# A change to a kernel

A Trainium2 kernel in raw Bass. Each change is traced through the code before it is run; then its result is given, and at the end why.

## The inputs

From the reference program:

~~~python
kernel_name = 'mk_conv_preact_d4_conv_nchw16_r2_c6fa05'
~~~

The reference program's inputs, by name, type and shape:

~~~text
x: float32 [8, 16, 112, 112]
L0_conv_w_qkv: float32 [48, 16]
L0_conv_w_proj: float32 [16, 16]
L0_conv_b_proj: float32 [16]
L0_conv_rel_pos_h: float32 [7, 1]
L0_conv_rel_pos_w: float32 [7, 1]
L1_conv_weight: float32 [16, 144]
L2_conv_W: float32 [4, 4, 48, 48, 3, 3]
L2_conv_b: float32 [4, 4, 48]
L3_conv_weight_int8: float32 [16, 16, 3, 3]
L3_conv_scale_weight: float32 [16]
L3_conv_bias: float32 [16]
~~~

## The kernel

This version passes the check below. Parts that the changes do not touch are left out, as marked.

~~~python
import numpy as np
import concourse.bass as bass
from concourse import mybir
from contextlib import ExitStack
FP32 = mybir.dt.float32
BF16 = mybir.dt.bfloat16
ALU = mybir.AluOpType
ACT = mybir.ActivationFunctionType
AX = mybir.AxisListType
B, CH, H, W = 8, 16, 112, 112
PW = 4
WPX = PW * PW
BLK = 8
BROWS = H // 4
XW = W // 2
BP = BLK * CH
WROWS = BROWS // PW
CHUNK = PW * XW
NWIN = XW // PW
SUBS = 2
SW = NWIN // SUBS
NSUB = WROWS * SUBS
G = H // 2
HG = G // 2
XP = W + 2
EPS = 1e-5
COLS, ROWS = 4, 4
RIGHT, UP, DOWN = 0, 1, 2
NQ = 4
QG = G // NQ
QX = W // NQ
QN = QG * QX
# ... lines 33 to 45 left out
INPUT = ("input", 2)
# ... lines 47 to 78 left out
def count_halos():
    n = {}
    need = {}
    def wrote(m, what, key):
        n[key] = n.get(key, 0) + n_dmas(key)
        need[m, what] = [(key, n[key])]
    for m in range(-1, B):
        if m < B - 1:
            wrote(m, "conv1", INPUT)
            wrote(m, "input", INPUT)
        for (cell, late) in body_of(m):
            need[m, cell] = [(key, n[key]) for key in in_places(*cell)]
# ... lines 91 to 96 left out
def halo_values(m, what):
    if isinstance(m, int):
        return [(key, 16 * v) for key, v in HALOS[m, what]]
    got = []
    for (key, v), (_, v1) in zip(HALOS[0, what], HALOS[1, what]):
        for j in range(B - 2):
            assert (key, v + j * (v1 - v)) in HALOS[j, what]
        got.append((key, m * (16 * (v1 - v)) + 16 * v))
    return got
PE_FIRST = {0: [("qkv", 0, 0), ("conv1", 0, 0), ("conv1", 1, 0), ("mean2", 0, 0), ("var2", 0, 0), ("qkv", 1, 0)],
            5: [("proj", 0, 0), ("qkv", 2, 0)], 12: [("proj", 1, 0), ("qkv", 3, 0)],
            19: [("proj", 2, 0), ("qkv", 4, 0)], 26: [("proj", 3, 0), ("qkv", 5, 0)],
            30: [("proj", 4, 0), ("qkv", 6, 0)], 35: [("proj", 5, 0)], 40: [("proj", 6, 0)],
            41: [("mean1", 0, 0)], 42: [("var1", 0, 0), ("mean0", 0, 1)], 43: [("var0", 0, 1)],
            45: [("qkv", 0, 1)], 46: [("conv1", 0, 1)], 47: [("conv1", 1, 1)], 48: [("mean2", 0, 1)],
            49: [("var2", 0, 1)]}
PE_MID = {2: [("qkv", 1, 0)], 7: [("proj", 0, 0), ("qkv", 2, 0)], 12: [("proj", 1, 0), ("qkv", 3, 0)],
          27: [("proj", 2, 0), ("qkv", 4, 0)], 44: [("proj", 3, 0), ("qkv", 5, 0)],
          49: [("proj", 4, 0), ("qkv", 6, 0)], 54: [("proj", 5, 0)], 59: [("proj", 6, 0)], 60: [("mean1", 0, 0)],
          61: [("var1", 0, 0), ("mean0", 0, 1)], 62: [("var0", 0, 1)], 64: [("qkv", 0, 1)],
          65: [("conv1", 0, 1)], 66: [("conv1", 1, 1)], 67: [("mean2", 0, 1), ("var2", 0, 1)]}
PE_BEFORE = {2: [("qkv", 1, 0)], 7: [("proj", 0, 0), ("qkv", 2, 0)], 12: [("proj", 1, 0), ("qkv", 3, 0)],
             27: [("proj", 2, 0), ("qkv", 4, 0)], 44: [("proj", 3, 0), ("qkv", 5, 0)],
# ... lines 120 to 126 stand in the diff
             33: [("exp", 12, 0)], 35: [("exp", 13, 0)], 45: [("qkv", 0, 1)], 46: [("exp", 0, 1)]}
ACT_MID = {2: [("qkv", 1, 0), ("exp", 1, 0)], 5: [("exp", 2, 0)], 7: [("qkv", 2, 0), ("exp", 3, 0)],
           9: [("exp", 4, 0)], 12: [("qkv", 3, 0), ("exp", 5, 0)], 19: [("exp", 6, 0)], 26: [("qkv", 4, 0)],
           27: [("exp", 7, 0)], 38: [("exp", 8, 0)], 44: [("qkv", 5, 0), ("exp", 9, 0)], 47: [("exp", 10, 0)],
           49: [("qkv", 6, 0), ("exp", 11, 0)], 51: [("exp", 12, 0)], 54: [("exp", 13, 0)], 64: [("qkv", 0, 1)],
           65: [("exp", 0, 1)]}
ACT_BEFORE = {2: [("qkv", 1, 0), ("exp", 1, 0)], 5: [("exp", 2, 0)], 7: [("qkv", 2, 0), ("exp", 3, 0)],
              9: [("exp", 4, 0)], 12: [("qkv", 3, 0), ("exp", 5, 0)], 19: [("exp", 6, 0)], 26: [("qkv", 4, 0)],
              27: [("exp", 7, 0)], 38: [("exp", 8, 0)], 44: [("qkv", 5, 0), ("exp", 9, 0)], 47: [("exp", 10, 0)],
              49: [("qkv", 6, 0), ("exp", 11, 0)], 51: [("exp", 12, 0)], 54: [("exp", 13, 0)]}
SP_FIRST = {1: [("xb", 1), ("input", 0)], 30: [("xa", 2)], 44: [("conv1", 1)], 47: [("xb", 2)],
            49: [("input", 1)]}
SP_MID = {35: [("x3", -1)], 48: [("xa", 2)], 63: [("conv1", 1)], 66: [("xb", 2)], 67: [("input", 1)]}
# ... lines 140 to 143 left out
def shared_in(m):
    return {-1: SHARED_FIRST, B - 2: SHARED_LATE, B - 1: SHARED_LAST}.get(m, SHARED_MID) if isinstance(m, int) else SHARED_MID
def n_shared(m, end):
    return sum(cell in shared_in(m) for cell, _, _ in units_in(m)[:end])
def vec_value(m, k):
    ahead, per = n_shared(-1, NF), sum(cell in SHARED_MID for cell, _, _ in UNITS)
    if not isinstance(m, int):
# ... lines 151 to 154 left out
def sides(m, first, mid, before, late={}, last={}):
    return {-1: first, B - 3: before, B - 2: late, B - 1: last}.get(m, mid) if isinstance(m, int) else mid
# ... lines 157 to 164 left out
def conv_block(nc, x, wqkv, wproj, bproj, rel_bias, w1, wc, bc, w3, sw3, b3, g_all, ident, out):
    ctx = ExitStack()
    with ctx:
        def sb(name, shape, dt=FP32):
            return ctx.enter_context(nc.sbuf_tensor(name, shape, dt))
        def sem(name):
            return ctx.enter_context(nc.semaphore(name))
        x3_dram = nc.dram_tensor("x3_scratch", [B, 128, QG * W], FP32, kind="Internal").ap()
        prm_dram = nc.dram_tensor("prm_scratch", [2, B * 2 * CH], FP32, kind="Internal").ap()
        amax_dram = nc.dram_tensor("amax_scratch", [128], FP32, kind="Internal").ap()
        P = [sb(f"pair{r}", [128, G, XP]) for r in range(ROWS)]
        S = [sb(f"half{k}", [128, HG, XP]) for k in range(3)]
        X2 = sb("stream2", [128, QG, W])
        X1 = sb("stream1", [128, QG, W])
        w_all = sb("w_cells", [128, W_ALL])
        w_c1 = sb("w_conv1", [128, 3 * 32])
        b_cell = sb("b_cells", [128, 3 * len(CELLS)])
        wq_sb = sb("w_qkv_sb", [BP, 3, BP])
        wp_sb = sb("w_proj_sb", [BP, 2, 2, 128])
        bp_sb = sb("b_proj_sb", [BP, 1])
        relb = sb("rel_bias_sb", [BP, WPX * WPX])
        ga = sb("g_all_sb", [128, 128])
        minus_half = sb("minus_half", [128, B])
        XA = sb("x_block", [BP, BROWS * XW])
        XB = sb("stream0", [128, QG, W])
        QKV = sb("qkv", [BP, 2, 3, CHUNK])
        E = sb("scores", [BP, 2, SW, WPX * WPX])
        mx = sb("score_max", [BP, SW * WPX])
        den = sb("softmax_sum", [BP, SW * WPX])
        att = sb("att", [BP, 3, CHUNK])
        st0 = sb("stats0", [BP, NQ, 6])
        st1 = sb("stats1", [BP, NQ, 6])
        st2 = sb("stats2", [128, NQ, 6])
        st3 = sb("stats3", [128, NQ, 6])
        mv0 = sb("meanvar0", [BP, 2])
        mv1 = sb("meanvar1", [BP, 2])
        mv2 = sb("meanvar2", [128, 2])
        cur3 = sb("meanvar3", [128, 4])
        all3 = sb("meanvar3_all", [128, 4, B])
        nm0 = sb("norm0", [BP, 4])
        nm1 = sb("norm1", [128, 4])
# ... lines 206 to 211 stand in the diff
        scF = sb("scale_last", [128, 8])
        swF = sb("sw_last", [128, 2])
        conv_ps = ctx.enter_context(nc.psum_tensor("conv_banks", [128, 4, 512], FP32))
        side_ps = ctx.enter_context(nc.psum_tensor("side_banks", [128, 3, 512], FP32))
        stat_ps = ctx.enter_context(nc.psum_tensor("stat_bank", [128, 512], FP32))
        relw = E[:, 0, 0, :]
        def stat(k):
            return stat_ps[:, CHUNK + 16 * k:CHUNK + 16 * (k + 1)]
        proj_ps = stat_ps[:, 0:CHUNK]
        E_LEN = SW * WPX * WPX
        spare = [P[r][:].rearrange("p g x -> p (g x)") for r in range(2)]
        first_chunk_E = [E[:].rearrange("p s w a -> p (s w a)").rearrange("p (b n) -> p b n", b=WPX)] + [
            spare[r][0:BP, 0:2 * E_LEN].rearrange("p (b n) -> p b n", b=WPX) for r in range(2)]
# ... lines 225 to 230 stand in the diff
        def row_max(m):
            return m[:].unsqueeze(2).to_broadcast([BP, SW * WPX, WPX])
        def first_sum(kind, k):
            return conv_ps[0:BP, 2 * (kind == "num") + k % 2, 0:CHUNK]
        flat = [t[:].rearrange("p g x -> p (g x)") for t in (*P, *S)]
        XF = [flat[t][:, 0:G * W] for t in range(2)]
        VF = flat[2]
        Q = [flat[3].bitcast(BF16)[:, t * G * XP:(t + 1) * G * XP].rearrange("p (g x) -> p g x", g=G)
             for t in range(2)]
        QH = [flat[4 + t].bitcast(BF16).rearrange("p (g x) -> p g x", g=G) for t in range(2)]
        w3f = w_all[:, 0:6 * 128]
        w3b = w_all[:, 6 * 128:9 * 128].bitcast(BF16)
        amaxF = w_all[:, 9 * 128:10 * 128]
# ... lines 244 to 249 stand in the diff
        w_in = sem("w_in")
        conv_done = sem("conv_done")
        relu_done = sem("relu_done")
        vec_relu_done = sem("vec_relu_done")
        added = sem("added")
        finished = sem("finished")
# ... lines 256 to 264 left out
        norm_sems = [{n: sem(f"{n}{k}") for n in ("meanvar_ready", "mean_done", "spread_ready",
# ... lines 266 to 273 left out
        first_chain = sem("first_chain")
# ... lines 275 to 278 left out
        proj_done = sem("proj_done")
        x1_ready = sem("x1_ready")
        c_ready = sem("c_ready")
        x3_stored = sem("x3_stored")
        halo = {("pair", r, g): sem(f"halo_{r}_{g}") for r in range(ROWS) for g in range(2)}
        halo[INPUT] = sem("halo_input")
        halo |= {("half", k): sem(f"halo_half{k}") for k in range(3)}
# ... lines 286 to 302 left out
        def wait_halos(eng, m, what, kinds=("pair", "half", "input")):
            for key, value in halo_values(m, what):
                if key[0] in kinds:
                    eng.wait_ge(halo[key], value)
        def unit_banks(k):
            return 2 * (k % 2)
        def unit_operands(k, cell, o, u, quarters):
            n = unit_banks(k)
            bias = 3 * CELLS.index(cell) + o
            key = out_place(*cell, o)
            far = has_single(*cell)
            for q in quarters:
                at = slice(32 * q, 32 * q + 32)
                top = BG * (q // 2)
                cols = slice(1 + BX * (q % 2), 1 + BX * (q % 2 + 1))
                b_ap = b_cell[at, bias:bias + 1]
                if key[0] == "half" and far:
                    for h in range(2):
                        yield (S[key[1]][64 * h:64 * h + 32, QG * u + top:QG * u + top + BG, cols],
                               conv_ps[at, n + h, 0:QN].rearrange("p (g j) -> p g j", j=BX), b_ap)
                    continue
                if key[0] == "half":
                    dst = S[key[1]][64 * u:64 * u + 32, :, cols].rearrange("p (b g) j -> p b g j", b=2
                                                                           )[:, :, top:top + BG]
                else:
                    own = P[key[1]][32 * key[2]:32 * key[2] + 32, :, cols]
                    if far:
                        dst = own.rearrange("p (b g) j -> p b g j", b=2)[:, :, QG * u + top:QG * u + top + BG]
# ... lines 331 to 343 stand in the diff
            def load_x(i):
                if not (isinstance(i, int) and i == 0):
                    sp.wait_ge(xn_ready, i * WROWS)
                for h in range(2):
                    for g in range(NQ):
                        at = 64 * h + 16 * g
                        sp.dma_start(XA[at:at + 16].rearrange("p (y w) -> p y w", w=XW),
                                     x[i][:, BROWS * g:BROWS * (g + 1), XW * h:XW * (h + 1)]).then_inc(x_in, 16)
            def load_xb(i):
                if not (isinstance(i, int) and i == 0):
                    sp.wait_ge(added1, i * NQ)
                for q in range(NQ):
                    for r in range(2):
                        at = 32 * q + 16 * r
                        sp.dma_start(XB[at:at + 16], x[i].rearrange("c (q g r) w -> q r c g w", q=NQ, r=2)[q, r]
                                     ).then_inc(xb_in, 16)
            def send_pair(key):
                T, own, s = P[key[1]], 32 * key[2], halo[key]
                at = 64 + own
                sp.dma_start(T[at:at + 16, 1:G], T[own + 16:own + 32, 0:G - 1]).then_inc(s, 16)
# ... lines 364 to 370 stand in the diff
                    load_xb(i)
                elif kind == "xa":
                    load_x(i)
                elif kind == "conv1":
                    send_input(i, 0)
                elif kind == "input":
                    send_input(i, 1)
                elif kind == "x3":
                    store_x3(i)
                elif kind == "last":
                    sp.wait_ge(conv_done, NS - 4)
                    sp.sem_inc(sp_held, 1)
                    sp.wait_ge(x3_stored, (B - 1) * 16)
                    load_last(0, 0, 4)
                    load_last(1, 4, B - 1)
            def store_x3(i):
                sp.wait_ge(finished, i + 1)
                sp.dma_start(x3_dram[i], X2[:].rearrange("p g w -> p (g w)")).then_inc(x3_stored, 16)
            def load_last(t, first, end):
                for i in range(first, end):
                    o = 32 * (i % 4)
                    sp.dma_start(XF[t][o:o + 32].rearrange("p (q n) -> p q n", q=NQ),
                                 x3_dram[i].rearrange("(q p) n -> p q n", q=NQ)).then_inc(xf_in[t], 16)
            def body(m):
                for k, (cell, o, u) in enumerate(units_in(m)):
                    for kind, d in sides(m, SP_FIRST, SP_MID, SP_BEFORE, SP_LATE, SP_LAST).get(k, []):
                        side_step(m, kind, d)
                    if u == 1 and cell != LAST:
                        sp.wait_ge(relu_done, unit_base(m) + k + 1)
                        if cell in shared_in(m):
                            sp.sem_inc(sp_held, 1)
                            sp.wait_ge(vec_relu_done, vec_value(m, k))
                        key = out_place(*cell, o)
                        send_half(sp, key) if key[0] == "half" else send_pair(key)
            load_x(0)
            for dst, src in ((ga[:], g_all), (wq_sb[:], wqkv), (relb[:], rel_bias[0].partition_broadcast(BP)),
# ... lines 407 to 409 left out
                sp.dma_start(dst, src).then_inc(consts_in, 16)
            sp.dma_start(w_all[:], wc).then_inc(w_in, 16)
            load_xb(0)
            load_x(1)
            sp.wait_ge(zeroed, N_ZERO)
# ... lines 415 to 421 left out
            sp.wait_ge(conv_done, NS)
            sp.dma_start(w3f, w3).then_inc(w3_in, 16)
            store_x3(B - 1)
            sp.wait_ge(x3_stored, B * 16)
            load_last(1, B - 1, B)
            sp.wait_ge(amax_ready, 1)
            for k in range(2):
                sp.dma_start(prm_dram[k].rearrange("(p b) -> p b", p=32), nm3[0:32, 2 + k, :]).then_inc(prm_out, 16)
            sp.dma_start(amax_dram.rearrange("(p b) -> p b", p=128), amx[:]).then_inc(prm_out, 16)
            sp.wait_ge(prm_out, 48)
            sp.dma_start(amaxF, amax_dram.partition_broadcast(128)).then_inc(prm_in, 16)
# ... lines 433 to 437 left out
            for t in range(2):
                for h in range(2):
                    sp.wait_ge(q_ready, t * NQ + (HG // 14 + 1 if h == 0 else NQ))
# ... lines 441 to 447 left out
            for t in range(2):
                for h in range(2):
                    sp.wait_ge(summed, t * 14 + 7 * (h + 1))
# ... lines 451 to 457 left out
            sp.wait_ge(out_stored, 2 * 2 * 8 * 16)
        @block.gpsimd
        def _(pool):
            pool.memset(minus_half[:], -0.5).then_inc(half_set, 1)
            pool.wait_ge(half_set, 1)
# ... lines 463 to 467 left out
            def rstd(i, k, nm, n):
                p = nm.shape[0]
                s = norm_sems[k]
                pool.wait_ge(s["base_ready"], i + 1)
                nc.gpsimd.tensor_tensor(nm[:, 2], nm[:, 1], minus_half[0:p, 0:n],
                                        ALU.pow).then_inc(s["rstd_done"], 1)
            def rstd_of(i, k):
                rstd(i, k, (nm0, nm1, nm2)[k][:].rearrange("p (k n) -> p k n", n=1), 1)
            rstd_of(0, 0)
            n = 0
            for T in (P[2], P[3], *S, P[0], P[1]):
                rows = T.shape[1]
                if T is P[0]:
                    pool.wait_ge(first_num_done, WROWS)
                    pool.wait_ge(att_ready, NSUB)
                n = clear(T[:, :, 0:XP:XP - 1], zeroed, n)
                for at, g in (((32, 0), (96, rows - 1)) if rows == HG else
                              ((64, 0), (96, 0), (64, rows - 1), (96, rows - 1))):
                    n = clear(T[at:at + 32, g, 1:XP - 1], zeroed, n)
# ... lines 487 to 499 left out
            for t in range(2):
                for T in (Q[t], QH[t]):
                    n = clear(T[:, :, 0:XP:XP - 1], q_zeroed, n)
                for g in (0, G - 1):
                    n = clear(QH[t][:, g, 1:XP - 1], q_zeroed, n)
            pool.wait_ge(q_zeroed, n)
# ... lines 506 to 514 stand in the diff
                            act.wait_ge(first_weighted, k - 1)
                    else:
                        act.wait_ge(att_ready, i * NSUB + SUBS * max(k - 1, 0))
                    nc.scalar.activation(QKV[:, k % 2], side_ps[0:BP, :, 0:CHUNK], ACT.Copy
                                         ).then_inc(qkv_ready, 1)
                else:
                    act.wait_ge(scores_ready, i * NSUB + k + 1)
                    e = first_E(k) if isinstance(m, int) and m == -2 else E[:, k % 2]
                    nc.scalar.activation(e, e, ACT.Exp).then_inc(exp_done, 1)
            def empty(m, k, cell, o, u):
                act.wait_ge(conv_done, unit_base(m) + k + (2 if cell == LAST and u == 0 else 1))
                if (cell, o, u) == ((0, 3), RIGHT, 0) and not (isinstance(m, int) and m < 0):
                    act.wait_ge(added, m + 1)
                if cell == LAST:
# ... lines 529 to 531 left out
                    src = conv_ps[:, n:n + 2, 0:QN].rearrange("p b (g j) -> p b g j", j=QX)
                    nc.scalar.activation(dst, src, ACT.Relu, bias=b_cell[:, bias:bias + 1]).then_inc(relu_done, 1)
                    return
                for dst, src, b_ap in unit_operands(k, cell, o, u, range(2 if cell in shared_in(m) else NQ)):
                    done = nc.scalar.activation(dst, src, ACT.Relu, bias=b_ap)
                done.then_inc(relu_done, 1)
            def body(m):
                for k, (cell, o, u) in enumerate(units_in(m)):
# ... lines 540 to 545 stand in the diff
            for k in range(WROWS):
                for s in range(SUBS):
                    side_step(-2, "exp", SUBS * k + s)
# ... lines 549 to 554 stand in the diff
            body(B - 3)
            body(B - 2)
            body(B - 1)
            act.wait_ge(scales_ready, 1)
            for t in range(2):
                act.wait_ge(xf_in[t], 4 * 16)
                for c in range(NQ):
# ... lines 562 to 571 left out
        def _(pe):
            def mean_step(i, k, mv, gmat, p, n=1):
                s = norm_sems[k]
                pe.wait_ge(s["meanvar_ready"], i + 1)
                nc.tensor.matmul(stat(k)[0:p, 0:n], gmat, mv[:, 0:n], start=True, stop=True).then_inc(s["mean_done"], 1)
            def var_step(i, k, mv, gmat, p, n=1):
                s = norm_sems[k]
# ... lines 579 to 581 left out
            def conv1(i, attending, half):
                if half == 0:
                    wait_halos(pe, i - 1, "conv1")
                    pe.wait_ge(qkv_ready, (i + 1) * WROWS + attending)
                else:
                    pe.wait_ge(added1, i * NQ + 1)
                pe.sem_inc(pe_held, 1)
                a, b = 2 * half, 2 * half + 1
                for xs in ((a, b), (b, a)):
                    for kx in range(3):
                        for s in range(NQ):
                            at = slice(64 * (s // 2), 64 * (s // 2) + 64)
# ... lines 594 to 598 left out
            def side_step(m, kind, k):
                i = m + 2
                if kind == "mean0":
                    if not (isinstance(i, int) and i == 0):
                        pe.wait_ge(norm_sems[1]["spread_ready"], i)
                        pe.sem_inc(pe_held, 1)
                    mean_step(i, 0, mv0, ga[:], BP)
                elif kind == "var0":
                    if not (isinstance(i, int) and i == 0):
                        pe.wait_ge(norm_sems[1]["base_ready"], i)
# ... lines 609 to 620 left out
                elif kind == "qkv":
                    pe.wait_ge(xn_ready, i * WROWS + k + 1)
                    pe.wait_ge(qkv_ready, i * WROWS + k)
                    if k and not (isinstance(m, int) and m == -2):
                        pe.wait_ge(added1, (m + 2) * NQ)
# ... lines 626 to 630 left out
                else:
                    pe.wait_ge(att_ready, i * NSUB + SUBS * (k + 1))
                    if not (isinstance(i, int) and i == 0 and k == 0):
                        pe.wait_ge(x1_ready, i * WROWS + k)
# ... lines 635 to 640 left out
            def conv_unit(m, k, cell, o, u, first):
# ... lines 642 to 649 left out
                if cell == LAST:
                    for kx in range(3):
                        w = w_all[:, W_PAIR[cell, o] + 32 * kx:W_PAIR[cell, o] + 32 * kx + 32]
                        for b in range(2):
                            at = QX * (2 * u + b) + kx
# ... lines 655 to 671 left out
                if single and (first or not has_pair(*cell)):
                    pe.sem_inc(pe_held, 1)
                T = S[single_place(*cell)[1]] if single else None
                for kx in range(3) if single else []:
                    at = W_SINGLE[cell, o] + 32 * kx
                    for q in range(NQ):
                        for h in range(2):
                            rows = slice(64 * h, 64 * h + 64)
                            done = nc.tensor.matmul(conv_ps[32 * q:32 * q + 32, n + h, 0:QN], w_all[rows, at:at + 32],
                                                    T[rows, QG * u + BG * (q // 2):QG * u + BG * (q // 2 + 1),
# ... lines 682 to 684 left out
            def body(m):
                seen = None
                for k, (cell, o, u) in enumerate(units_in(m)):
                    for kind, j, d in sides(m, PE_FIRST, PE_MID, PE_BEFORE).get(k, []):
                        side_step(m + d, kind, j)
# ... lines 690 to 694 left out
            def first_sums(kind, k, done_sem):
                e = first_chunk_E[k % 3]
                for b in range(WPX):
                    done = nc.tensor.matmul(first_sum(kind, k), eye, e[:, b], start=b == 0, stop=b == WPX - 1)
                done.then_inc(done_sem, 1)
            def first_num(k):
                pe.wait_ge(first_weighted, k + 1)
                if k >= 2:
                    pe.wait_ge(att_ready, SUBS * (k - 1))
                first_sums("num", k, first_num_done)
            side_step(-2, "mean0", 0)
            side_step(-2, "var0", 0)
# ... lines 707 to 713 stand in the diff
                pe.wait_ge(exp_done, SUBS * (k + 1))
                if k >= 2:
                    pe.wait_ge(att_ready, SUBS * (k - 1))
# ... lines 717 to 724 stand in the diff
            side_step(-1, "mean0", 0)
            side_step(-1, "var0", 0)
            pe.wait_ge(zeroed, N_ZERO)
            pe.wait_ge(w_in, 16)
            body(-1)
            with pe.Fori(0, B - 3) as m:
# ... lines 731 to 740 left out
            for s in range(28):
                t, g = s // 14, 4 * (s % 14)
                if g % HG == 0:
                    pe.wait_ge(q_halo[t][g // HG], 8 * 16)
                if s >= 4:
                    pe.wait_ge(summed, s - 4 + 1)
                for q in range(6):
                    T, dx = (Q, QH)[q // 3][t], q % 3
                    done = nc.tensor.matmul(conv_ps[:, s % 4, 0:4 * W], w3b[:, q * 128:(q + 1) * 128],
                                            T[:, g:g + 4, dx:dx + W], start=q == 0, stop=q == 5)
                done.then_inc(conv3_done, 1)
        @block.vector
        def _(dve):
            class Chain:
# ... lines 755 to 758 left out
                def inc(self, ins):
                    self.n += 1
                    return ins.then_inc(self.s, 1)
                def wait(self):
                    dve.wait_ge(self.s, self.i * self.per + self.n)
                def hold(self):
                    self.wait()
                    dve.sem_inc(held, 1)
# ... lines 767 to 770 left out
            first = Chain(first_chain, 0)
            main_ = Chain(main_chain, MAIN_CHAIN)
            last = Chain(last_chain, 0)
            def centre(i, k, ch, mv, dev, n=1):
                s = norm_sems[k]
# ... lines 776 to 778 left out
                ch.wait()
                ch.inc(nc.vector.tensor_tensor(dev, dev, dev, ALU.mult))
                ch.wait()
                nc.vector.tensor_tensor(mv[:, n:2 * n], mv[:, n:2 * n], dev, ALU.add).then_inc(s["spread_ready"], 1)
            def spread(i, k, ch, nm, n=1):
                s = norm_sems[k]
# ... lines 785 to 790 left out
                ch.wait()
                nc.vector.scalar_tensor_tensor(nm[:, 3 * n:4 * n], nm[:, 0:n], -1.0, nm[:, 2 * n:3 * n],
                                               ALU.mult, ALU.mult).then_inc(s["norm_ready"], 1)
            def norm(i, k, ch, mv, dev, nm, n=1):
                centre(i, k, ch, mv, dev, n)
                spread(i, k, ch, nm, n)
            def block_stats(k, rows, st, mv, ch):
                for c in range(NQ):
                    ch.inc(nc.vector.bn_stats(st[:, c, :], rows[:, c * QN:(c + 1) * QN]))
                ch.hold()
                nc.vector.bn_aggr(mv[:], st[:].rearrange("p c k -> p (c k)")).then_inc(norm_sems[k]["meanvar_ready"], 1)
            def normalise_chunk(i, k):
                if k == 0:
                    dve.wait_ge(norm_sems[0]["norm_ready"], i + 1)
                    dve.sem_inc(held, 1)
                dve.wait_ge(proj_done, i * WROWS + max(k - 2, 0))
                nc.vector.tensor_scalar(att[:, k % 3], XA[:, k * CHUNK:(k + 1) * CHUNK], nm0[:, 2:3], nm0[:, 3:4],
                                        ALU.mult, ALU.add).then_inc(xn_ready, 1)
            def normalise_stream(n, nm, i, last_read=None):
                X = (XB, X1)[n - 1]
                dve.wait_ge(norm_sems[n]["norm_ready"], i + 1)
                if n == 1 and last_read is not None:
                    dve.sem_inc(held, 1)
                    dve.wait_ge(conv_done, last_read)
                for q in range(NQ):
                    at = slice(32 * q, 32 * q + 32)
                    h, lo = q // 2, QG * (q % 2)
                    nc.vector.tensor_scalar(S[INPUT[1]][64 * h:64 * h + 32, lo:lo + QG, 1:W + 1], X[at], nm[at, 2:3],
                                            nm[at, 3:4], ALU.mult, ALU.add).then_inc(c_ready, 1)
# ... lines 820 to 827 left out
            def products(i, j, ch, e):
                k, s = divmod(j, SUBS)
                if s == 0:
                    dve.wait_ge(qkv_ready, i * WROWS + k + 1)
                lo, hi = s * SW * WPX, (s + 1) * SW * WPX
                shape = [BP, SW, WPX, WPX]
                q = QKV[:, k % 2, 0, lo:hi].rearrange("p (w a) -> p w a", a=WPX).unsqueeze(3).to_broadcast(shape)
                key = QKV[:, k % 2, 1, lo:hi].rearrange("p (w a) -> p w a", a=WPX).unsqueeze(2).to_broadcast(shape)
                e4 = e.rearrange("p w (a b) -> p w a b", a=WPX)
                ch.inc(nc.vector.tensor_tensor(e4, q, key, ALU.mult))
                ch.wait()
                ch.inc(nc.vector.tensor_tensor(e, e, relb[:].unsqueeze(1).to_broadcast([BP, SW, WPX * WPX]), ALU.add))
                ch.wait()
            def scores(i, j, ch, e, m):
# ... lines 842 to 845 left out
                ch.wait()
                nc.vector.tensor_tensor(ea, ea, row_max(m), ALU.subtract).then_inc(scores_ready, 1)
            def weigh(i, j):
# ... lines 849 to 857 left out
                side.wait()
                side.inc(nc.vector.tensor_tensor(e4, e4, v, ALU.mult))
                side.inc(nc.vector.reciprocal(den[:], den[:]))
                side.wait()
                side.inc(nc.vector.tensor_reduce(mx[:], ea, AX.X, ALU.add))
                side.wait()
                nc.vector.tensor_tensor(att[:, k % 3, lo:hi], mx[:], den[:], ALU.mult).then_inc(att_ready, 1)
            def residual(i, k):
                dve.wait_ge(proj_done, i * WROWS + k + 1)
                if k == 0:
                    dve.sem_inc(held, 1)
                    dve.wait_ge(xb_in, (i + 1) * N_LOAD * 16)
                rows = XB[:].rearrange("p g w -> p (g w)")[:, k * CHUNK:(k + 1) * CHUNK]
                nc.vector.scalar_tensor_tensor(rows, proj_ps, bp_sb[:, 0:1], rows, ALU.add, ALU.add
                                               ).then_inc(x1_ready, 1)
            def stream_stats(ch, X, st):
                rows = X[:].rearrange("p g w -> p (g w)")
                for c in range(NQ):
                    ch.inc(nc.vector.bn_stats(st[:, c, :], rows[:, c * QN:(c + 1) * QN]))
            def first_normalise(k):
                if k == 0:
                    dve.wait_ge(norm_sems[0]["norm_ready"], 1)
# ... lines 880 to 882 left out
                nc.vector.tensor_scalar(first_xn[k % 2], XA[:, k * CHUNK:(k + 1) * CHUNK], nm0[:, 2:3], nm0[:, 3:4],
                                        ALU.mult, ALU.add).then_inc(xn_ready, 1)
            def first_scores(k):
                if k >= 3:
                    dve.wait_ge(first_num_done, k - 2)
                dve.wait_ge(qkv_ready, k + 1)
                for s in range(SUBS):
                    j = SUBS * k + s
                    e = first_E(j)
                    lo, hi = s * SW * WPX, (s + 1) * SW * WPX
# ... lines 893 to 906 stand in the diff
            def first_weigh(k):
                e4 = first_chunk_E[k % 3].rearrange("p b (w a) -> p b w a", a=WPX)
                v = QKV[:, k % 2, 2, :].rearrange("p (w b) -> p b w", b=WPX).unsqueeze(3).to_broadcast(
                    [BP, WPX, SUBS * SW, WPX])
                dve.wait_ge(first_den_done, k + 1)
                nc.vector.tensor_tensor(e4, e4, v, ALU.mult).then_inc(first_weighted, 1)
            def first_divide(k):
                if k:
                    dve.wait_ge(att_ready, SUBS * k)
                dve.wait_ge(first_den_done, k + 1)
                first.inc(nc.vector.reciprocal(first_den, first_sum("den", k)))
                dve.wait_ge(first_num_done, k + 1)
                first.wait()
                if k >= 3:
                    dve.wait_ge(proj_done, k - 2)
                nc.vector.tensor_tensor(att[:, k % 3], first_sum("num", k), first_den, ALU.mult
                                        ).then_inc(att_ready, SUBS)
            def first_attention():
                first.start(0)
                dve.wait_ge(x_in, N_LOAD * 16)
                block_stats(0, XA[:], st0, mv0, first)
                norm(0, 0, first, mv0, nm0[:, 3:4], nm0)
# ... lines 929 to 931 left out
                for k in range(WROWS):
                    if k + 2 < WROWS:
                        first_normalise(k + 2)
                    if k + 1 < WROWS:
                        first_scores(k + 1)
                    first_weigh(k)
                    if k >= 1:
# ... lines 939 to 947 stand in the diff
                block_stats(1, XB[:].rearrange("p g w -> p (g w)"), st1, mv1, ch)
                if more:
                    dve.wait_ge(x_in, (i + 2) * N_LOAD * 16)
                    block_stats(0, XA[:], st0, mv0, ch)
                centre(i, 1, ch, mv1, dev1[:])
                if more:
                    centre(i + 1, 0, ch, mv0, nm0[:, 3:4])
                spread(i, 1, ch, nm1)
                if more:
                    spread(i + 1, 0, ch, nm0)
                normalise_stream(1, nm1, i, last_read)
                if more:
                    normalise_chunk(i + 1, 0)
            def add_conv1(i):
                second.start(i)
                for xq in range(NQ):
                    dve.wait_ge(conv1_done, i * 2 + xq // 2 + 1)
                    cols = slice(QX * xq, QX * (xq + 1))
                    src = side_ps[:, xq % 3, 0:QN].rearrange("p (g j) -> p g j", j=QX)
                    nc.vector.tensor_tensor(X1[:, :, cols], src, XB[:, :, cols], ALU.add).then_inc(added1, 1)
                dve.wait_ge(added1, (i + 1) * NQ)
                stream_stats(second, X1, st2)
                second.hold()
                nc.vector.bn_aggr(mv2[:], st2[:].rearrange("p c k -> p (c k)")
                                  ).then_inc(norm_sems[2]["meanvar_ready"], 1)
                norm(i, 2, second, mv2, nm2[:, 3:4], nm2)
                normalise_stream(2, nm2, i)
                second.end()
            def finish(m, i):
# ... lines 977 to 980 left out
                nc.vector.tensor_tensor(X2[:], P[3][:, 1:1 + QG, 1:W + 1], X2[:], ALU.add).then_inc(added, 1)
# ... lines 982 to 985 left out
                nc.vector.tensor_reduce(cur3[:, 3:4], rows, AX.X, ALU.min).then_inc(finished, 1)
                main_.hold()
                main_.inc(nc.vector.bn_aggr(cur3[:, 0:2], st3[:].rearrange("p c k -> p (c k)")))
                main_.wait()
# ... lines 990 to 996 left out
            def body(m):
# ... lines 998 to 1011 left out
                scores(i, 0, side, E[:, 0], mx)
                add_conv1(m + 1)
                for j in range(NSUB):
                    if j % SUBS == 0 and j // SUBS + 1 < WROWS:
                        normalise_chunk(i, j // SUBS + 1)
                    if j + 1 < NSUB:
                        scores(i, j + 1, side, E[:, (j + 1) % 2], mx)
# ... lines 1019 to 1029 left out
                    if j == 9:
                        move_stream(m + 1)
                    if j > SUBS and j % SUBS == 1:
                        residual(i, j // SUBS - 1)
                last_read = unit_base(m) + 1 + units_in(m).index(((1, 1), RIGHT, 1))
                more = not (isinstance(m, int) and m == B - 3)
                turn(i, side, last_read, more)
# ... lines 1037 to 1044 stand in the diff
                body(m)
            body(B - 3)
            body(B - 2)
            body(B - 1)
            dve.wait_ge(main_chain, B * MAIN_CHAIN)
            last.start(0)
            f3 = all3[:].rearrange("p k b -> p (k b)")
            n3 = nm3[:].rearrange("p k b -> p (k b)")
            nc.vector.tensor_copy(nm3[:, 0, :], all3[:, 0, :]).then_inc(norm_sems[3]["meanvar_ready"], 1)
            norm(0, 3, last, f3[:, 0:2 * B], ext[:, 1, :], n3, B)
            dve.wait_ge(norm_sems[3]["norm_ready"], 1)
            rstd3, shift3 = nm3[:, 2, :], nm3[:, 3, :]
            for k in range(2):
                last.inc(nc.vector.tensor_tensor(ext[:, k, :], all3[:, 2 + k, :], rstd3, ALU.mult))
            last.wait()
            for k in range(2):
                last.inc(nc.vector.tensor_tensor(ext[:, k, :], ext[:, k, :], shift3, ALU.add))
            last.wait()
            last.inc(nc.vector.scalar_tensor_tensor(ext[:, 0, :], ext[:, 1, :], -1.0, ext[:, 0, :], ALU.mult, ALU.max))
            last.wait()
            nc.vector.tensor_reduce(amx[:], ext[:, 0, :], AX.X, ALU.max).then_inc(amax_ready, 1)
# ... lines 1066 to 1069 left out
            last.inc(nc.vector.tensor_reduce(scF[:, 0:1], amaxF, AX.X, ALU.max))
            last.wait()
            last.inc(nc.vector.tensor_scalar(scF[:, 0:1], scF[:, 0:1], 2.0 ** -7, None, ALU.mult))
            last.wait()
            last.inc(nc.vector.reciprocal(scF[:, 1:2], scF[:, 0:1]))
            last.inc(nc.vector.tensor_tensor(scF[:, 6:7], scF[:, 0:1], swF[:, 0:1], ALU.mult))
            last.wait()
            last.inc(nc.vector.tensor_scalar(scF[:, 2:4], prmF[:, 0, :], scF[:, 1:2], None, ALU.mult))
            last.inc(nc.vector.tensor_scalar(scF[:, 4:6], prmF[:, 1, :], scF[:, 1:2], None, ALU.mult))
            last.wait()
            nc.vector.tensor_copy(scF[:, 7:8], scF[:, 6:7]).then_inc(scales_ready, 1)
            dve.wait_ge(q_zeroed, N_QZERO)
            for t in range(2):
                for c in range(NQ):
                    v = VF[:, c * 14 * W:(c + 1) * 14 * W]
                    dve.wait_ge(v_ready, t * NQ + c + 1)
                    last.inc(nc.vector.tensor_scalar(v, v, 127.0, -127.0, ALU.min, ALU.max))
                    last.wait()
                    nc.vector.tensor_scalar(Q[t][:, 14 * c:14 * (c + 1), 1:W + 1], v.rearrange("p (g w) -> p g w", w=W),
                                            ROUND, ROUND, ALU.add, ALU.subtract).then_inc(q_ready, 1)
            for s in range(28):
# ... lines 1091 to 1093 left out
                nc.vector.tensor_tensor(xc, conv_ps[:, s % 4, 0:4 * W], xc, ALU.add).then_inc(summed, 1)
N_CONST = 11
N_LOAD = 2 * NQ
# ... lines 1097 to 1113 left out
def _arrays(a):
# ... lines 1115 to 1118 left out
    for k in range(BLK):
# ... lines 1120 to 1122 left out
        for r in range(2):
            at = 32 * (k % NQ) + 16 * r
# ... lines 1125 to 1127 left out
    rel = np.stack([a["L0_conv_rel_pos_h"][idx[0].ravel(), 0], a["L0_conv_rel_pos_w"][idx[1].ravel(), 0]])
# ... lines 1129 to 1131 left out
    for kind, at in (("pair", W_PAIR), ("single", W_SINGLE)):
# ... lines 1133 to 1171 left out
~~~

## The check

Each version is built for the chip and then run in the instruction-level simulator with its race detector on. The run must end, and the outputs must be finite and agree with the reference within bounds. A version can fail by a data race, a semaphore race, a deadlock, NaN or inf, wrong values, a read of memory that it has not written, or a refusal by the build. The simulator fills memory that was never written with NaN and refuses most reads of bytes that still belong to an earlier tile.

## Change 1, to the kernel above

~~~diff
--- before.py
+++ after.py
@@ -120,7 +120,7 @@
              49: [("proj", 4, 0), ("qkv", 6, 0)], 54: [("proj", 5, 0)], 59: [("proj", 6, 0)],
              60: [("mean1", 0, 0)], 61: [("var1", 0, 0)], 64: [("conv1", 0, 1), ("conv1", 1, 1)],
              65: [("mean2", 0, 1)], 66: [("var2", 0, 1)]}
-ACT_FIRST = {0: [("qkv", 0, 0), ("exp", 0, 0), ("qkv", 1, 0), ("exp", 1, 0)], 3: [("exp", 2, 0)],
+ACT_FIRST = {0: [("qkv", 0, 0), ("exp", 0, 0), ("halo", 1, 0), ("qkv", 1, 0), ("exp", 1, 0)], 3: [("exp", 2, 0)],
              5: [("qkv", 2, 0)], 6: [("exp", 3, 0)], 9: [("exp", 4, 0)], 11: [("qkv", 3, 0)],
              13: [("exp", 5, 0)], 16: [("exp", 6, 0)], 19: [("qkv", 4, 0), ("exp", 7, 0)], 23: [("exp", 8, 0)],
              26: [("qkv", 5, 0), ("exp", 9, 0)], 28: [("exp", 10, 0)], 30: [("qkv", 6, 0), ("exp", 11, 0)],
@@ -206,6 +206,7 @@
         nm2 = sb("norm2", [128, 4])
         nm3 = sb("norm3", [128, 4, B])
         dev1 = sb("deviation1", [BP, 1])
+        warm = sb("warm", [128, B])
         ext = sb("extremes", [128, 2, B])
         amx = sb("extreme", [128, 1])
         prmF = sb("prm_last", [128, 2, 2])
@@ -225,6 +226,9 @@
         eye = spare[1][0:BP, 2 * E_LEN:2 * E_LEN + BP]
         first_xn = [spare[0][0:BP, 2 * E_LEN + h * CHUNK:2 * E_LEN + (h + 1) * CHUNK] for h in range(2)]
         first_den = spare[0][0:BP, 2 * E_LEN + 2 * CHUNK:2 * E_LEN + 3 * CHUNK]
+        first_rel = spare[0][0:BP, 2 * E_LEN + 3 * CHUNK:2 * E_LEN + 3 * CHUNK + WPX * WPX]
+        at_max = 2 * E_LEN + 3 * CHUNK + WPX * WPX
+        first_max = spare[0][0:BP, at_max:at_max + E_LEN // 2].rearrange("p (b n) -> p b n", b=WPX // 2)
         def first_E(j):
             lo = j % SUBS * SW * WPX
             return first_chunk_E[j // SUBS % 3][:, :, lo:lo + SW * WPX]
@@ -244,6 +248,7 @@
         consts_in = sem("consts_in")
         zeroed = sem("zeroed")
         half_set = sem("half_set")
+        warmed = sem("warmed")
         relb_ready = sem("relb_ready")
         x_in = sem("x_in")
         xb_in = sem("xb_in")
@@ -331,13 +336,22 @@
                     else:
                         dst = own[:, HG * u:HG * (u + 1), :].rearrange("p (b g) j -> p b g j", b=2)[:, :, top:top + BG]
                 yield dst, conv_ps[at, n:n + 2, 0:QN].rearrange("p b (g j) -> p b g j", j=BX), b_ap
+        def send_side(eng, key, at):
+            T, s = S[key[1]], halo[key]
+            eng.dma_start(T[at + 32:at + 48, 1:HG], T[at + 16:at + 32, 0:HG - 1]).then_inc(s, 16)
+            eng.dma_start(T[at + 48:at + 64, 0:HG - 1], T[at:at + 16, 1:HG]).then_inc(s, 16)
+        def send_seam(eng, key, way):
+            T, s = S[key[1]], halo[key]
+            if way == 0:
+                eng.dma_start(T[96:112, 0], T[16:32, HG - 1]).then_inc(s, 16)
+            else:
+                eng.dma_start(T[48:64, HG - 1], T[64:80, 0]).then_inc(s, 16)
         def send_half(eng, key):
             T, s = S[key[1]], halo[key]
             for at in (0, 64):
-                eng.dma_start(T[at + 32:at + 48, 1:HG], T[at + 16:at + 32, 0:HG - 1]).then_inc(s, 16)
-                eng.dma_start(T[at + 48:at + 64, 0:HG - 1], T[at:at + 16, 1:HG]).then_inc(s, 16)
-            eng.dma_start(T[96:112, 0], T[16:32, HG - 1]).then_inc(s, 16)
-            eng.dma_start(T[48:64, HG - 1], T[64:80, 0]).then_inc(s, 16)
+                send_side(eng, key, at)
+            send_seam(eng, key, 0)
+            send_seam(eng, key, 1)
         block = ctx.enter_context(nc.Block())
         @block.sync
         def _(sp):
@@ -364,7 +378,11 @@
                 sp.dma_start(T[at + 16:at + 32, 0:G - 1], T[own:own + 16, 1:G]).then_inc(s, 16)
             def send_input(i, which):
                 sp.wait_ge(c_ready, i * 2 * NQ + (which + 1) * NQ)
-                send_half(sp, INPUT)
+                if isinstance(i, int) and i == 0:
+                    send_side(sp, INPUT, 0)
+                    send_seam(sp, INPUT, 0)
+                else:
+                    send_half(sp, INPUT)
             def side_step(m, kind, d):
                 i = m + 1 + d
                 if kind == "xb":
@@ -506,9 +524,15 @@
             rstd(0, 3, nm3[:], B)
         @block.scalar
         def _(act):
+            def first_halo(which):
+                act.wait_ge(c_ready, (which + 1) * NQ)
+                send_side(act, INPUT, 64)
+                send_seam(act, INPUT, 1)
             def side_step(m, kind, k):
                 i = m + 2
-                if kind == "qkv":
+                if kind == "halo":
+                    first_halo(k)
+                elif kind == "qkv":
                     act.wait_ge(qkv_done, i * WROWS + k + 1)
                     if isinstance(m, int) and m == -2:
                         if k >= 2:
@@ -540,6 +564,8 @@
                     for kind, j, d in sides(m, ACT_FIRST, ACT_MID, ACT_BEFORE).get(k, []):
                         side_step(m + d, kind, j)
                     empty(m, k, cell, o, u)
+            act.wait_ge(half_set, 1)
+            nc.scalar.activation(warm[:], minus_half[:], ACT.Exp).then_inc(warmed, 1)
             act.wait_ge(consts_in, N_CONST * 16)
             side_step(-2, "qkv", 0)
             side_step(-2, "qkv", 1)
@@ -549,6 +575,7 @@
                 if k and k + 1 < WROWS:
                     side_step(-2, "qkv", k + 1)
             act.wait_ge(zeroed, N_ZERO)
+            first_halo(0)
             body(-1)
             with act.Fori(0, B - 3) as m:
                 body(m)
@@ -707,7 +734,7 @@
             side_step(-2, "qkv", 0)
             side_step(-2, "qkv", 1)
             for k in range(WROWS):
-                if k >= 1:
+                if 1 <= k < WROWS - 1:
                     first_num(k - 1)
                 if k >= 2:
                     side_step(-2, "proj", k - 2)
@@ -717,8 +744,9 @@
                 first_sums("den", k, first_den_done)
                 if k + 2 < WROWS:
                     side_step(-2, "qkv", k + 2)
+            first_num(WROWS - 2)
+            first_num(WROWS - 1)
             side_step(-2, "proj", WROWS - 2)
-            first_num(WROWS - 1)
             side_step(-2, "proj", WROWS - 1)
             side_step(-2, "mean1", 0)
             side_step(-2, "var1", 0)
@@ -893,14 +921,20 @@
                     shape = [BP, WPX, SW, WPX]
                     q = QKV[:, k % 2, 0, lo:hi].rearrange("p (w a) -> p w a", a=WPX).unsqueeze(1).to_broadcast(shape)
                     key = QKV[:, k % 2, 1, lo:hi].rearrange("p (w b) -> p b w", b=WPX).unsqueeze(3).to_broadcast(shape)
-                    rel = relb[:].rearrange("p (a b) -> p b a", b=WPX).unsqueeze(2).to_broadcast(shape)
+                    rel = first_rel.rearrange("p (b a) -> p b a", b=WPX).unsqueeze(2).to_broadcast(shape)
                     e4 = e.rearrange("p b (w a) -> p b w a", a=WPX)
                     first.inc(nc.vector.tensor_tensor(e4, q, key, ALU.mult))
                     first.wait()
                     first.inc(nc.vector.tensor_tensor(e4, e4, rel, ALU.add))
                     first.wait()
+                    first.inc(nc.vector.tensor_tensor(first_max, e[:, 0:8], e[:, 8:16], ALU.max))
+                    first.wait()
+                    for n in (4, 2):
+                        first.inc(nc.vector.tensor_tensor(first_max[:, 0:n], first_max[:, 0:n], first_max[:, n:2 * n],
+                                                          ALU.max))
+                        first.wait()
                     dve.wait_ge(scores_ready, j)
-                    first.inc(nc.vector.tensor_reduce(mx[:], e.rearrange("p b n -> p n b"), AX.X, ALU.max))
+                    first.inc(nc.vector.tensor_tensor(mx[:], first_max[:, 0], first_max[:, 1], ALU.max))
                     first.wait()
                     nc.vector.tensor_tensor(e, e, mx[:].unsqueeze(1).to_broadcast([BP, WPX, SW * WPX]), ALU.subtract
                                             ).then_inc(scores_ready, 1)
@@ -939,9 +973,24 @@
                         first_divide(k - 1)
                     if k >= 2:
                         residual(0, k - 2)
+                first_divide(WROWS - 1)
                 residual(0, WROWS - 2)
-                first_divide(WROWS - 1)
-                turn(0, first, None, True)
+                xb = XB[:].rearrange("p g w -> p (g w)")
+                dve.wait_ge(x1_ready, WROWS - 1)
+                for c in range(NQ - 1):
+                    first.inc(nc.vector.bn_stats(st1[:, c, :], xb[:, c * QN:(c + 1) * QN]))
+                residual(0, WROWS - 1)
+                dve.wait_ge(x1_ready, WROWS)
+                first.inc(nc.vector.bn_stats(st1[:, NQ - 1, :], xb[:, (NQ - 1) * QN:]))
+                first.hold()
+                nc.vector.bn_aggr(mv1[:], st1[:].rearrange("p c k -> p (c k)")
+                                  ).then_inc(norm_sems[1]["meanvar_ready"], 1)
+                norm(0, 1, first, mv1, dev1[:], nm1)
+                normalise_stream(1, nm1, 0)
+                dve.wait_ge(x_in, 2 * N_LOAD * 16)
+                block_stats(0, XA[:], st0, mv0, first)
+                norm(1, 0, first, mv0, nm0[:, 3:4], nm0)
+                normalise_chunk(1, 0)
             def turn(i, ch, last_read, more):
                 residual(i, WROWS - 1)
                 dve.wait_ge(x1_ready, (i + 1) * WROWS)
@@ -1037,8 +1086,12 @@
                 if more:
                     side.end()
             dve.wait_ge(consts_in, N_CONST * 16)
+            flip = "p (a b) -> p b a"
+            nc.vector.tensor_tensor(first_rel.rearrange("p (b a) -> p b a", b=WPX), relb[:].rearrange(flip, b=WPX),
+                                    relw.rearrange(flip, b=WPX), ALU.add).then_inc(relb_ready, 1)
+            dve.wait_ge(relb_ready, 1)
             nc.vector.tensor_tensor(relb[:], relb[:], relw, ALU.add).then_inc(relb_ready, 1)
-            dve.wait_ge(relb_ready, 1)
+            dve.wait_ge(relb_ready, 2)
             first_attention()
             body(-1)
             with dve.Fori(0, B - 3) as m:
~~~

### Trace

1. Hunks in order.
 - ACT_FIRST unit 0 gains `("halo", 1, 0)`.
 - New SBUF `warm` [128, B].
 - New views `first_rel` and `first_max` in `spare[0]` (P[0]).
 - New semaphore `warmed`.
 - `send_half` splits into `send_side` and `send_seam`.
 - `send_input` for i == 0 sends half; the scalar engine's `first_halo` sends the rest.
 - An early Exp into `warm`, and `first_halo(0)` before `body(-1)`.
 - The tensor queue defers `first_num(5)` past the last den sum and runs `first_num(6)` before proj 5.
 - First scores use `first_rel` and a max tree.
 - `turn(0, ...)` is unrolled and reordered in `first_attention`.
 - `relb_ready` now counts to 2.

2. Sizes. XW = 56, NWIN = 14, SW = 7, E_LEN = 1792, CHUNK = 224. `first_den` ends at 3584 + 672 = 4256. `first_rel` is 4256..4512 and `first_max` 4512..5408. P[0] holds 56·114 = 6384 floats, so both fit without overlapping `first_xn`, `first_den` or E chunk 1 (0..3584). `warm` adds 32 bytes; W_ALL is not printed, so no space total is formed.

3. `first_rel` contents. It is viewed "(b a) -> p b a" and written from relb and relw, both viewed "(a b) -> p b a", so entry (b, a) holds rel[a, b] as the old view did. The first add increments `relb_ready` to 1. `dve.wait_ge(relb_ready, 1)` stands before relb is overwritten, and the wait for 2 before any use. relw lies in E, which the scores overwrite only after that wait.

4. Could Pool's clearing of P[0] meet `first_rel` or `first_max`? Pool waits `first_num_done` 7 and `att_ready` 14 before P[0]. The 14 comes from `first_divide(6)`, issued after every score, and each read was waited for through `first.wait()`. That closes it.

5. Max tree. e is [128, 16, 112]. The first max gives 8 rows; n = 4 and n = 2 fold rows 0:4 with 4:8, then 0:2 with 2:4; the last max takes rows 0 and 1 into mx. All 16 are covered, and a wait follows each op. The in-place outputs have exactly the access pattern of in0, and in1 is disjoint. `dve.wait_ge(scores_ready, j)` still precedes the mx write, so the previous subtraction has read mx. Inputs start at partition 0 in SBUF, which meets the Trainium skill's advice on Vector operands starting in the same quadrant.

6. Tensor order, k = 5: num(4), proj 3, den(5). At k = 6, proj 4 waits `att_ready` 10 (divide 4, in Vector's k = 5, fed by num(4)) and `x1_ready` 4 (residual 3, same trip). den(6) into bank 0 waits `att_ready` 10, so divide 4 has read den(4). Then num(5) needs `first_weighted` 6 and num(6) needs 7.
 Vector at k = 6: weigh(6) after den 7, then divide(5) after num 6, then residual 4 after proj 4. No member waits on a later one.

7. PSUM banks there. num(6) writes bank 2; its earlier reader divide 4 is covered by `att_ready` 10. Meanwhile divide(5) reads bank 1 and bank 3. Different banks, so the collision that the Trainium skill describes for two engines on one bank and quadrant does not arise.

8. The tail: is there a cycle? `first_divide(6)` waits `att_ready` 12, `first_num_done` 7 and `proj_done` 4, all independent of residual 5. It sets 14. proj 5 needs 12 and `x1_ready` 5 (residual 4). residual 5 needs `proj_done` 6. proj 6 needs 14 and `x1_ready` 6, which also orders its write to `proj_ps` after residual 5's read. residual 6 follows. It runs through.

9. Split statistics. QN = 14·28 = 392; three pieces cover 0..1176, while residuals 0..5 cover 0..1344, and the wait is for `x1_ready` 6. residual 6 writes 1344..1568, disjoint from those reads. The fourth piece 1176..1568 waits for 7. `first.hold()` covers all four before `bn_aggr`.

10. Norm order. Tensor runs mean1, var1, then mean0 for block 1, which waits norm 1's `spread_ready` 1 and norm 0's `meanvar_ready` 2. Vector now produces the latter after finishing norm 1, so the stat bank is not written while Vector reads it. The old `turn` also needed Pool's rstd for 1 before that for 0, since `spread(i, 1)` preceded `spread(i + 1, 0)`; Pool's own lines are left out. `x_in` 256 comes from `load_x(1)`, gated by `xn_ready` 7, all of which first_normalise supplies; SP issues it without needing the new steps.

11. Halo bytes. The old six DMAs are side 0 (2), side 64 (2) and two seams. SP sends side 0 and seam 0; the scalar queue sends side 64 and seam 1. Six increments of 16 remain, 96 per send. Sources rows 0:32 and 64:96 are written under `c_ready` 4, waited for on both queues. Destination edges cleared by Pool are covered by `act.wait_ge(zeroed, N_ZERO)`. The SP lines around its first `send_input` are left out, though `sp.wait_ge(zeroed, N_ZERO)` stands printed before them. The two queues' destinations are disjoint: rows 32:48, 48:64 up to HG-2 and 96:112 at 0 against 48:64 at HG-1, 96:112 from 1, and 112:128.

12. Could the second send's increments satisfy the wait for 96? Both halves wait `c_ready` 8. Those four come from `normalise_stream(2, nm2, 0)`, after both conv1 halves, whose first half follows `wait_halos` for all 96. So every first-send increment precedes any second-send one. A third send needs `c_ready` 12, behind `conv_done` for `last_read`, after the 192 wait. This also orders the overwrites against tensor reads.

13. Does `("halo", 1, 0)` in unit 0 deadlock? Scalar does qkv 0 and exp 0, then blocks for `c_ready` 8. Vector reaches it through scores(1, 0) and `add_conv1(0)`. The tensor queue runs qkv 0, conv1 both halves, mean2, var2, with qkv 1 afterwards. conv1's qkv wait needs `(i + 1) * WROWS + attending`; the caller's `attending` is left out, but at most 8 is available before qkv 1 in tensor order itself. No step needs scalar's qkv 1 or a unit's emptying. SP's own half at unit 1 needs only `added1` 4 and `c_ready` 8.

14. Does `first_halo(0)` stall anything? `c_ready` 4 needs norm 1, done by Vector, tensor and Pool; scalar has finished its first exps. No cycle.

15. Warm Exp. It reads `minus_half` after `half_set` 1, Pool's memset of the full tensor. `warm` has no reader, `warmed` no wait.

16. Weighing. No fault was found. The riskiest new access is the scalar queue's share of the input halo, closed by `act.wait_ge(c_ready, (which + 1) * NQ)` together with conv1's wait for all six DMAs. The remaining doubt lies in left-out Pool and SP lines. The forecast is a pass.

Verdict before the run: it passes the check (chance of passing: 88 in 100).

### Result

The version passed the check. It also gave the right result on a Trainium2 chip.

## Why change 1 passed

A near version failed with a data race:

~~~text
RaceCondition: Single-core race (core 0)
READ(stream0) without proper synchronization with prior op WRITE(stream0) which is DVE instruction #145, but this READ is only synchronized with DVE instructions through #143.
[cut]
~~~

From that version to this one:

~~~diff
--- before.py
+++ after.py
@@ -977,4 +977,5 @@
                 residual(0, WROWS - 2)
                 xb = XB[:].rearrange("p g w -> p (g w)")
+                dve.wait_ge(x1_ready, WROWS - 1)
                 for c in range(NQ - 1):
                     first.inc(nc.vector.bn_stats(st1[:, c, :], xb[:, c * QN:(c + 1) * QN]))
~~~

The place most easily broken is the split statistics in `first_attention`. With QN = 392, the loop over `NQ - 1` pieces reads columns 0..1176 of XB. `residual(0, WROWS - 2)`, issued just before, is residual 5, which writes 1120..1344 in place. The third piece, 784..1176, therefore reads 56 columns (1120..1176) that this Vector instruction has just written.

`dve.wait_ge(x1_ready, WROWS - 1)` waits for 6, the increment residual 5 makes on completion. Residual 6 writes 1344..1568, and `dve.wait_ge(x1_ready, WROWS)` covers it before the last piece.

The near version differs only by lacking the first wait. Its message names a READ of `stream0` (XB) against a Vector write, #145, synchronised only through #143. The pair is likely residual 5 and the third `bn_stats`. #143 is likely the reciprocal in `first_divide(6)`, whose completion `first.wait()` awaits.

The rule comes from a page of the Trainium skill: the Vector DRAIN does not make a same-engine read-after-write safe, and a semaphore removes the hazard. The message enforces it. Before the change, `turn` waited `(i + 1) * WROWS` before any statistics. The near version on a chip is not run.

The trace in hindsight. Step 9 decides the spot where the near version fails: pieces 0..1176, residuals 0..5 covering 0..1344, and the wait for `x1_ready` 6 all recount correctly. It does not single out the 56-column overlap, and step 16 ranks the input halo as riskier, but the closing line is the right one.

Step 10 on Pool's order, step 11 on SP's first `send_input`, and step 13 on `attending` rest partly on left-out lines. The passing run settles those doubts for this build in the simulator; the chip run gave the right result as well.

To carry over. When statistics over an in-place-updated buffer are split so that early pieces run before the last update, compute each piece's column range against each write's range, and check for a completion wait on the last overlapping write even when both run on the Vector engine.
